# A change to a kernel

A Trainium2 kernel in Tile for eight cores. Each change is traced through the code before it is run; then its result is given, and at the end why.

## The reference

~~~python
import numpy as np
import jax
import jax.numpy as jnp
def _softmax(x, axis=-1):
    return jax.nn.softmax(x, axis=axis)
def _gelu(x):
    return jax.nn.gelu(x, approximate=True)
def _silu(x):
    return jax.nn.silu(x)
def _sigmoid(x):
    return jax.nn.sigmoid(x)
def _layernorm(x, axis=-1, eps=1e-05):
    m = jnp.mean(x, axis=axis, keepdims=True)
    v = jnp.var(x, axis=axis, keepdims=True)
    return (x - m) / jnp.sqrt(v + eps)
def _scatter_add(tgt, idx, src, axis=0):
    return tgt.at[idx].add(src)
def _segment_sum(src, seg, n):
    return jax.ops.segment_sum(src, seg, n)
kernel_name = 'mk_prb_d1_jaxref_r8_709e4a'
def setup_float32(seed: int=0):
    np.random.seed(seed)
    _w = jnp.asarray
    def _L0_attn_setup():
        import jax, jax.numpy as jnp
        import numpy as np
        B, S, D = (4, 256, 256)
        H, HD = (16, 128)
        key = jax.random.key(0)
        ks = jax.random.split(key, 5)
        sd = 1.0 / np.sqrt(D)
        return {'hidden_states': jax.random.normal(ks[0], (B, S, D), dtype=jnp.float32), 'Wq': jax.random.uniform(ks[1], (D, H * HD), jnp.float32, -sd, sd), 'Wk': jax.random.uniform(ks[2], (D, H * HD), jnp.float32, -sd, sd), 'Wv': jax.random.uniform(ks[3], (D, H * HD), jnp.float32, -sd, sd), 'Wo': jax.random.uniform(ks[4], (H * HD, D), jnp.float32, -sd, sd)}
    _L0_attn_in = _L0_attn_setup()
    def _L0_ffn_setup():
        import jax, jax.numpy as jnp
        import numpy as np
        HID = 256
        INTER = 1024
        NEXP = 8
        TOPK = 2
        EPS = 1e-05
        def _mock_fused_moe(x, selected_experts, routing_weights, expert_weight):
            y = jnp.einsum('bsh,hd->bsd', x, expert_weight)
            scale = routing_weights.sum(axis=-1, keepdims=True)
            return y * scale
        key = jax.random.key(0)
        ks = jax.random.split(key, 6)
        s = lambda fan_in: 1.0 / np.sqrt(fan_in)
        return {'hidden_states': jax.random.normal(ks[0], (4, 512, HID), dtype=jnp.float32), 'gate_w': jax.random.uniform(ks[1], (HID, NEXP), jnp.float32, -s(HID), s(HID)), 'up_w': jax.random.uniform(ks[2], (HID, INTER), jnp.float32, -s(HID), s(HID)), 'down_w': jax.random.uniform(ks[3], (INTER, HID), jnp.float32, -s(INTER), s(INTER)), 'expert_weight': jax.random.normal(ks[4], (HID, HID), dtype=jnp.float32), 'ln_gamma': jnp.ones((HID,), jnp.float32), 'ln_beta': jnp.zeros((HID,), jnp.float32)}
    _L0_ffn_in = _L0_ffn_setup()
    _d = {'L0_attn_hidden_states': _L0_attn_in['hidden_states'], 'L0_attn_Wq': _L0_attn_in['Wq'], 'L0_attn_Wk': _L0_attn_in['Wk'], 'L0_attn_Wv': _L0_attn_in['Wv'], 'L0_attn_Wo': _L0_attn_in['Wo'], 'L0_ffn_gate_w': _L0_ffn_in['gate_w'], 'L0_ffn_up_w': _L0_ffn_in['up_w'], 'L0_ffn_down_w': _L0_ffn_in['down_w'], 'L0_ffn_expert_weight': _L0_ffn_in['expert_weight'], 'L0_ffn_ln_gamma': _L0_ffn_in['ln_gamma'], 'L0_ffn_ln_beta': _L0_ffn_in['ln_beta']}
    _x0 = _d['L0_attn_hidden_states']
    _d['L0_attn_hidden_states'] = jax.random.normal(jax.random.fold_in(jax.random.key(0), 1), (4, 1024, 256), dtype=_x0.dtype)
    del _x0
    return _d
def reference_float32(L0_attn_hidden_states, L0_attn_Wq, L0_attn_Wk, L0_attn_Wv, L0_attn_Wo, L0_ffn_gate_w, L0_ffn_up_w, L0_ffn_down_w, L0_ffn_expert_weight, L0_ffn_ln_gamma, L0_ffn_ln_beta):
    def _L0_attn_ref(hidden_states, Wq, Wk, Wv, Wo):
        import jax, jax.numpy as jnp
        import numpy as np
        B, S, D = (4, 256, 256)
        H, HD = (16, 128)
        b, s, _ = hidden_states.shape
        q = (hidden_states @ Wq).reshape(b, s, H, HD).transpose(0, 2, 1, 3)
        k = (hidden_states @ Wk).reshape(b, s, H, HD).transpose(0, 2, 1, 3)
        v = (hidden_states @ Wv).reshape(b, s, H, HD).transpose(0, 2, 1, 3)
        scale = HD ** (-0.5)
        scores = jnp.einsum('bhqd,bhkd->bhqk', q, k) * scale
        causal = jnp.tril(jnp.ones((s, s), dtype=bool))
        scores = jnp.where(causal, scores, jnp.float32(-jnp.inf))
        probs = jax.nn.softmax(scores, axis=-1)
        out = jnp.einsum('bhqk,bhkd->bhqd', probs, v)
        out = out.transpose(0, 2, 1, 3).reshape(b, s, H * HD)
        return out @ Wo
    def _L0_ffn_ref(hidden_states, gate_w, up_w, down_w, expert_weight, ln_gamma, ln_beta):
        import jax, jax.numpy as jnp
        import numpy as np
        HID = 256
        INTER = 1024
        NEXP = 8
        TOPK = 2
        EPS = 1e-05
        def _mock_fused_moe(x, selected_experts, routing_weights, expert_weight):
            y = jnp.einsum('bsh,hd->bsd', x, expert_weight)
            scale = routing_weights.sum(axis=-1, keepdims=True)
            return y * scale
        residuals = hidden_states
        logits = jnp.einsum('bsh,he->bse', hidden_states, gate_w)
        routing_weights, selected_experts = jax.lax.top_k(logits, TOPK)
        h = jnp.einsum('bsh,hi->bsi', residuals, up_w)
        h = jnp.square(jax.nn.relu(h))
        shared_out = jnp.einsum('bsi,ih->bsh', h, down_w)
        moe_out = _mock_fused_moe(hidden_states, selected_experts, routing_weights, expert_weight)
        y = shared_out + moe_out
        mu = y.mean(axis=-1, keepdims=True)
        var = jnp.mean(jnp.square(y - mu), axis=-1, keepdims=True)
        return (y - mu) * jax.lax.rsqrt(var + EPS) * ln_gamma + ln_beta
    x = L0_attn_hidden_states
    xn = _layernorm(x, axis=-1)
    x = x + _L0_attn_ref(xn, L0_attn_Wq, L0_attn_Wk, L0_attn_Wv, L0_attn_Wo) + _L0_ffn_ref(xn, L0_ffn_gate_w, L0_ffn_up_w, L0_ffn_down_w, L0_ffn_expert_weight, L0_ffn_ln_gamma, L0_ffn_ln_beta)
    return x
_drawn_inputs = setup_float32
def setup_float32(seed=0):
    import zlib
    import numpy as np
    out = dict(_drawn_inputs(seed))
    spreads = {'L0_ffn_ln_gamma': (1.0, 0.2), 'L0_ffn_ln_beta': (0.0, 0.1)}
    factors = {}
    for name, (base, spread) in spreads.items():
        noise = np.random.default_rng([zlib.crc32(name.encode()), seed]).standard_normal(out[name].shape)
        drawn = base * np.exp(spread * noise) if base else spread * noise
        out[name] = jnp.asarray(drawn.astype(out[name].dtype))
    for name, factor in factors.items():
        out[name] = (out[name] * factor).astype(out[name].dtype)
    return out
def setup_inputs():
    return {k: jnp.asarray(v).astype(jnp.bfloat16) for k, v in setup_float32(0).items()}
def reference(**inputs):
    out = reference_float32(**{k: v.astype(jnp.float32) for k, v in inputs.items()})
    return jax.tree.map(lambda v: v.astype(jnp.bfloat16), out)
~~~

## The kernel

This version passes the check below.

~~~python
from contextlib import ExitStack
import concourse.bass as bass
from concourse import mybir
from concourse.libnrt import (
    PhysicalAddress,
    get_dma_mask_from_physical,
    logical_to_physical_core_id,
)
BF = mybir.dt.bfloat16
F32 = mybir.dt.float32
ACTF = mybir.ActivationFunctionType
ALU = mybir.AluOpType
POOL = mybir.EngineType.Pool
PE = mybir.EngineType.PE
DVE = mybir.EngineType.DVE
ACT = mybir.EngineType.Activation
S = 1024
NT = 8
D = 256
NH = 8
HD = 128
CH = 512
SCALE = HD ** -0.5
EPS = 1e-5
ALL = [list(range(8))]
def input_shard_spec():
    return {
        "L0_attn_hidden_states": (("core_a", "core_b"), None, None),
        "L0_attn_Wq": (None, "hbm"),
        "L0_attn_Wk": (None, "hbm"),
        "L0_attn_Wv": (None, "hbm"),
        "L0_attn_Wo": ("hbm", None),
    }
def rank0_phys(arm):
    lg, node = arm.logical, arm.node_id_4
    return logical_to_physical_core_id(lg % 128 - lg % 8, node & 1, trn_type="TRN2")
def send_to_rank0(tc, cc, sem, slot_ap, part):
    for arm in tc.SwitchCoreId([POOL]):
        target = rank0_phys(arm)
        pa = PhysicalAddress.from_phys(target)
        cc.remote_dma(
            slot_ap(arm.logical % 8), part, remote_sem=sem, pid=pa.pnc,
            routing_id=arm.pa.rid, dma_engine_mask=get_dma_mask_from_physical(arm.pa.phys, target),
        )
def wait_on_rank0(tc, cc, sem, recv):
    for arm in tc.SwitchCoreId([POOL]):
        if arm.logical % 8 == 0:
            target = rank0_phys(arm)
            total = 0
            for r in range(8):
                src = logical_to_physical_core_id(arm.logical % 128 + r, arm.node_id_4 & 1, trn_type="TRN2")
                total += bin(get_dma_mask_from_physical(src, target)).count("1")
            cc.wait_inc(sem, total, acquire=[recv])
def kernel(tc, ins, outs):
    nc = tc.nc
    x = ins["L0_attn_hidden_states"]
    out = outs[0]
    wq, wk, wv, wo = (ins["L0_attn_W" + c] for c in "qkvo")
    with ExitStack() as es:
        const = es.enter_context(tc.sbuf_pool(name="const", bufs=1))
        work = es.enter_context(tc.sbuf_pool(name="work", bufs=3))
        ps = es.enter_context(tc.psum_pool(name="ps", bufs=1))
        nc.scalar.preload_act_table_set("natural_log_exp_and_others")
        xt = const.tile([128, NT, D], BF, name="xt")
        def load_x(t):
            nc.sync.dma_start(out=xt[:, t:t + 2, :], in_=x[0, t * 128:(t + 2) * 128, :].rearrange("(t p) d -> p t d", p=128))
        def weight(eng, name, w, parts=1):
            t = const.tile([128, w.shape[0] // 128, w.shape[1]], BF, name=name)
            n = w.shape[1] // parts
            for i in range(parts):
                eng.dma_start(out=t[:, :, i * n:(i + 1) * n], in_=w[:, i * n:(i + 1) * n].rearrange("(k p) n -> p k n", p=128))
            return t
        load_x(0)
        load_x(2)
        wv_s = weight(nc.sync, "wv_s", wv, 2)
        load_x(4)
        load_x(6)
        wq_s = weight(nc.sync, "wq_s", wq)
        wk_s = weight(nc.sync, "wk_s", wk)
        pid = nc.partition_id()
        half = pid % 2
        epst = const.tile([128, 1], F32, name="epst")
        nc.vector.memset(epst[:], EPS)
        warm = const.tile([128, 512], BF, name="warm")
        nc.vector.memset(warm[:], 0.0)
        ident = const.tile([128, 128], BF, name="ident")
        nc.gpsimd.memset(ident[:], 1.0)
        nc.gpsimd.affine_select(out=ident[:], in_=ident[:], pattern=[[1, 128]], compare_op=ALU.is_equal, fill=0.0, base=0, channel_multiplier=-1)
        vaug = const.tile([128, NT, NH, 130], BF, name="vaug")
        nc.gpsimd.memset(vaug[:, :, :, 128:130], 1.0)
        resf = const.tile([128, NT, 256], BF, name="resf")
        nc.gpsimd.memset(resf[:].bitcast(F32), 0.0)
        recv0 = const.tile([128, 8, 4, 256], BF, name="recv0")
        recv1 = const.tile([128, 4, 8, 256], BF, name="recv1")
        nc.gpsimd.memset(recv0[:].bitcast(F32), 0.0)
        nc.gpsimd.memset(recv1[:].bitcast(F32), 0.0)
        cc = es.enter_context(tc.collective(replica_groups=ALL, shared_outs=[recv0[:], recv1[:]], sems=5))
        xnT = const.tile([128, 2, S], BF, name="xnT")
        xfT = const.tile([128, 2, 512], BF, name="xfT")
        qT = const.tile([128, NH, S], BF, name="qT")
        kT = const.tile([128, NH, S], BF, name="kT")
        oT = const.tile([128, NH, S], BF, name="oT")
        hT = const.tile([128, 8, 512], BF, name="hT")
        part = const.tile([128, NT, 256], BF, name="part")
        def bank(tag, dt=F32, cols=512):
            bufs = {"sp": 5, "op": 2}[tag]
            return ps.tile([128, cols], dt, name=tag, tag=tag, bufs=bufs)
        tpb = ps.tile([128, 4, 256], BF, name="tpb")
        tpn = [0]
        def tslot():
            tpn[0] += 1
            return tpb[:, tpn[0] % 4, :]
        es.enter_context(tc.manual_schedule(engines={PE, POOL, DVE, ACT}))
        cols = [0]
        def mm(o, lhsT, rhs, start, stop):
            nc.tensor.matmul(o, lhsT=lhsT, rhs=rhs, start=start, stop=stop)
            cols[0] += rhs.free_size()
        def tt(o, i, idn):
            nc.tensor.transpose(o, i, idn)
            cols[0] += 128
        late = []
        def defer(n, f):
            late.append((cols[0] + n, f))
        w_ps = bank("sp")
        def rstd_of(var_ap, r):
            nc.scalar.activation(out=r, in_=var_ap, func=ACTF.Ln, bias=epst[:])
            nc.scalar.activation(out=r, in_=r, func=ACTF.Exp, scale=-0.5)
        mvs = const.tile([128, NT, 2], F32, name="mvs")
        rss = const.tile([128, NT], F32, name="rss")
        def stats(t):
            st = work.tile([128, 6], F32, name="st", bufs=8)
            nc.vector.bn_stats(out=st[:], in_=xt[:, t, :])
            return lambda: nc.vector.bn_aggr(out=mvs[:, t, :], in_=st[:])
        def rstd(t, n):
            rstd_of(mvs[:, t:t + n, 1], rss[:, t:t + n])
        def apply(t):
            xn = work.tile([128, D], BF, name="xn", bufs=8)
            nc.vector.tensor_scalar(out=xn[:], in0=xt[:, t, :], scalar1=mvs[:, t, 0:1], scalar2=rss[:, t:t + 1], op0=ALU.subtract, op1=ALU.mult)
            return xn
        def ln_tr(t, xn):
            pt = tslot()
            for k in range(2):
                tt(pt[:, k * 128:(k + 1) * 128], xn[:, k * 128:(k + 1) * 128], ident[:])
            nc.vector.tensor_copy(out=xnT[:, :, t * 128:(t + 1) * 128], in_=pt.rearrange("p (k q) -> p k q", k=2))
        def proj_qk(w_s, dst, h, c, eng):
            p = bank("sp")
            for k in range(2):
                mm(p[:], lhsT=w_s[:, k, h * 128:(h + 1) * 128], rhs=xnT[:, k, c * CH:(c + 1) * CH], start=k == 0, stop=k == 1)
            eng(out=dst[:, h, c * CH:(c + 1) * CH], in_=p[:])
        def proj_v(t, g, eng=None):
            p = bank("sp")
            for k in range(2):
                mm(p[:], lhsT=xnT[:, k, t * 128:(t + 1) * 128], rhs=wv_s[:, k, g * 512:(g + 1) * 512], start=k == 0, stop=k == 1)
            (eng or nc.scalar.copy)(out=vaug[:, t, g * 4:(g + 1) * 4, 0:128], in_=p[:].rearrange("p (h d) -> p h d", h=4))
        def score_groups(c):
            d = 4 * c
            return [[(j, 0)] for j in range(d)] + [[(d, 0)], [(d + 1, 1), (d + 3, 3)], [(d + 2, 2)]]
        def scores(h, c, g, blocks):
            sp = bank("sp")
            pt = work.tile([128, CH], BF, name="pt", tag="pt", bufs=16)
            o = 0
            for (j, q0) in g:
                w = CH - q0 * 128
                mm(sp[:, o:o + w], lhsT=kT[:, h, j * 128:(j + 1) * 128], rhs=qT[:, h, c * CH + q0 * 128:(c + 1) * CH], start=True, stop=True)
                for q in range(q0, 4):
                    blocks[j, q] = pt[:, o + (q - q0) * 128:o + (q - q0 + 1) * 128]
                o += w
            nc.scalar.activation(out=pt[:, 0:o], in_=sp[:, 0:o], func=ACTF.Exp, scale=SCALE)
            for (j, q0) in g:
                if j >= 4 * c:
                    b = blocks[j, q0]
                    nc.gpsimd.affine_select(out=b, in_=b, pattern=[[1, 128]], compare_op=ALU.is_ge, fill=0.0, base=0, channel_multiplier=-1)
        opt = {}
        def pv(h, c, q, blocks):
            if q % 2 == 0:
                opt[h, c] = bank("op")
            op = opt[h, c][:].rearrange("p (i n) -> p i n", i=2)
            for j in range(4 * c + q + 1):
                mm(op[:, q % 2, 0:129], lhsT=blocks[j, q], rhs=vaug[:, j, h, 0:129], start=j == 0, stop=j == 4 * c + q)
            if q % 2 == 0:
                return
            rl = work.tile([128, 2], F32, name="rl")
            nc.vector.reciprocal(out=rl[:], in_=op[:, :, 128])
            ob = work.tile([128, 2, 128], BF, name="ob", bufs=4)
            nc.vector.tensor_tensor(out=ob[:], in0=op[:, :, 0:128], in1=rl[:].unsqueeze(2).broadcast_to([128, 2, 128]), op=ALU.mult)
            def tr():
                tp = tslot()
                for i in range(2):
                    tt(tp[:, i * 128:(i + 1) * 128], ob[:, i, :], ident[:])
                q0 = (4 * c + q - 1) * 128
                nc.vector.tensor_copy(out=oT[:, h, q0:q0 + 256], in_=tp)
            defer(2600, tr)
        def ffn_in(c):
            nc.vector.tensor_copy(out=xfT[:, :, c * 256:(c + 1) * 256], in_=xnT[:, :, bass.ds(c * 512 + half * 256, 256)])
        def ffn_up(c, m0):
            cs = slice(c * 256, (c + 1) * 256)
            p = bank("sp")
            for i in range(2):
                m = m0 + i
                for k in range(2):
                    mm(p[:, i * 256:(i + 1) * 256], lhsT=up_s[:, k, m * 128:(m + 1) * 128], rhs=xfT[:, k, cs], start=k == 0, stop=k == 1)
            r = work.tile([128, 512], BF, name="relu")
            nc.scalar.activation(out=r[:], in_=p[:], func=ACTF.Relu)
            r3 = r[:].rearrange("p (i n) -> p i n", i=2)
            nc.vector.tensor_tensor(out=hT[:, m0:m0 + 2, cs], in0=r3, in1=r3, op=ALU.mult)
        moes = {}
        def ffn_moe(t):
            p = bank("sp")
            for k in range(2):
                mm(p[:, 0:264], lhsT=xfT[:, k, t * 128:(t + 1) * 128], rhs=eg_s[:, k, :], start=k == 0, stop=k == 1)
            top = work.tile([128, 8], F32, name="top")
            nc.vector.max(out=top[:], in_=p[:, 256:264])
            sc = work.tile([128, 1], F32, name="sc")
            nc.vector.tensor_tensor(out=sc[:], in0=top[:, 0:1], in1=top[:, 1:2], op=ALU.add)
            moes[t] = work.tile([128, 256], F32, name="moe", bufs=4)
            nc.scalar.activation(out=moes[t][:], in_=p[:, 0:256], func=ACTF.Copy, scale=sc[:])
        def ffn_down(t):
            p = bank("sp")
            for m in range(8):
                mm(p[:, 0:256], lhsT=hT[:, m, t * 128:(t + 1) * 128], rhs=dn_s[:, m, :], start=m == 0, stop=m == 7)
            y = work.tile([128, 256], F32, name="y")
            nc.vector.tensor_tensor(out=y[:], in0=p[:, 0:256], in1=moes[t][:], op=ALU.add)
            st = work.tile([128, 6], F32, name="st2")
            mv = work.tile([128, 2], F32, name="mv2")
            nc.vector.bn_stats(out=st[:], in_=y[:])
            nc.vector.bn_aggr(out=mv[:], in_=st[:])
            r = work.tile([128, 1], F32, name="rs1")
            def norm():
                nc.vector.tensor_scalar(out=y[:], in0=y[:], scalar1=mv[:, 0:1], scalar2=r[:], op0=ALU.subtract, op1=ALU.mult)
                nc.gpsimd.tensor_tensor(out=y[:], in0=y[:], in1=gam[:], op=ALU.mult)
                nc.gpsimd.tensor_tensor(out=y[:], in0=y[:], in1=bet[:], op=ALU.add)
            defer(1500, lambda: rstd_of(mv[:, 1:2], r[:]))
            defer(2500, norm)
            defer(9000, lambda: nc.vector.tensor_tensor(out=resf[:, bass.ds((t // 2) * 4 + half * 2 + t % 2, 1), :], in0=y[:].unsqueeze(1), in1=xf[:, t:t + 1, :], op=ALU.add))
        wop = {}
        def wo_tile(t, hs, tag="sp"):
            if 0 in hs:
                wop[t] = bank(tag)
            for h in hs:
                mm(wop[t][:, 0:256], lhsT=oT[:, h, t * 128:(t + 1) * 128], rhs=wo_s[:, h, :], start=h == 0, stop=h == NH - 1)
            if NH - 1 in hs:
                nc.vector.tensor_tensor(out=part[:, t, :], in0=wop[t][:, 0:256], in1=resf[:, t, :], op=ALU.add)
        def out_tiles(t0, n, eng):
            for t in range(t0, t0 + n):
                o = work.tile([128, 4, 256], BF, name="fin", bufs=4)
                r = recv0[:, :, t, :] if t < 4 else recv1[:, t - 4, :, :]
                r = r.rearrange("p (b s) d -> p b s d", s=2)
                eng.tensor_tensor(out=o[:], in0=r[:, :, 0, :], in1=r[:, :, 1, :], op=ALU.add)
                nc.sync.dma_start(out=out[:, t * 128:(t + 1) * 128, :].rearrange("b p d -> p b d"), in_=o[:])
        def run(atom):
            atom()
            for e in list(late):
                if e[0] <= cols[0]:
                    late.remove(e)
                    e[1]()
        def flush():
            while late:
                late.pop(0)[1]()
        def mix(ss, os):
            done = 0
            for i, s in enumerate(ss):
                run(s)
                upto = (i + 1) * len(os) // len(ss)
                for o in os[done:upto]:
                    run(o)
                done = upto
        def merge(a, b):
            r, done = [], 0
            for i, o in enumerate(a):
                r.append(o)
                upto = (i + 1) * len(b) // len(a)
                r += b[done:upto]
                done = upto
            return r + b[done:]
        vcopy, acopy = nc.vector.tensor_copy, nc.scalar.copy
        P = lambda f, *a: (lambda: f(*a))
        def warm_up(n):
            for _ in range(n):
                nc.tensor.matmul(w_ps[:], lhsT=warm[:, 0:128], rhs=warm[:], start=True, stop=True)
        warm_up(8)
        g0, g1 = stats(0), stats(1)
        g0()
        g1()
        rstd(0, 2)
        g2 = stats(2)
        xn = [apply(0), apply(1)]
        ln_tr(0, xn[0])
        warm_up(1)
        ln_tr(1, xn[1])
        g3 = stats(3)
        g2()
        g3()
        rstd(2, 2)
        xn += [apply(2), apply(3)]
        proj_v(0, 0)
        proj_v(0, 1)
        ln_tr(2, xn[2])
        proj_v(1, 0)
        proj_v(1, 1)
        ln_tr(3, xn[3])
        eg_s = const.tile([128, 2, 264], BF, name="eg_s")
        nc.sync.dma_start(out=eg_s[:, :, 0:256], in_=ins["L0_ffn_expert_weight"][:, :].rearrange("(k p) n -> p k n", p=128))
        nc.sync.dma_start(out=eg_s[:, :, 256:264], in_=ins["L0_ffn_gate_w"][:, :].rearrange("(k p) n -> p k n", p=128))
        up_s = weight(nc.sync, "up_s", ins["L0_ffn_up_w"])
        dn_s = weight(nc.sync, "dn_s", ins["L0_ffn_down_w"])
        gam = const.tile([128, 256], BF, name="gam")
        bet = const.tile([128, 256], BF, name="bet")
        nc.sync.dma_start(out=gam[:], in_=ins["L0_ffn_ln_gamma"][:].partition_broadcast(128))
        nc.sync.dma_start(out=bet[:], in_=ins["L0_ffn_ln_beta"][:].partition_broadcast(128))
        wo_s = weight(nc.sync, "wo_s", wo)
        xf = const.tile([128, 4, D], BF, name="xf")
        for c in range(2):
            nc.sync.dma_start(
                out=xf[:, 2 * c:2 * c + 2, :],
                in_=x[0, bass.ds(c * 512 + half * 256, 256), :].rearrange("(t p) d -> p t d", p=128),
            )
        proj_v(2, 0)
        proj_v(2, 1)
        gs = [stats(t) for t in range(4, 8)]
        for g in gs:
            g()
        rstd(4, 4)
        xn += [apply(t) for t in range(4, 8)]
        proj_v(3, 0)
        proj_v(3, 1)
        proj_qk(wq_s, qT, 0, 0, vcopy)
        proj_qk(wk_s, kT, 0, 0, acopy)
        prev = None
        fill = [P(ln_tr, 4, xn[4]), P(ln_tr, 5, xn[5]), P(ln_tr, 6, xn[6]), P(ln_tr, 7, xn[7])]
        ffn_in(0)
        f2 = [P(ffn_up, 0, 0), P(ffn_up, 0, 2), P(ffn_up, 0, 4), P(ffn_up, 0, 6), P(ffn_moe, 0), P(ffn_moe, 1), P(ffn_down, 0), P(ffn_down, 1)]
        f3 = [P(proj_v, t, g) for t in range(4, 8) for g in range(2)]
        fill += [a for ab in zip(f3, f2) for a in ab]
        per = -(-len(fill) // NH)
        for h in range(NH):
            blocks = {}
            ss = [P(scores, h, 0, g, blocks) for g in score_groups(0)]
            nh, ncn = (h + 1, 0) if h + 1 < NH else (0, 1)
            os = [P(proj_qk, wq_s, qT, nh, ncn, vcopy), P(proj_qk, wk_s, kT, nh, ncn, acopy)]
            os += fill[h * per:(h + 1) * per]
            mix(ss, merge(os, [P(pv, h - 1, 0, q, prev) for q in range(4)] if h else []))
            prev = blocks
        ffn_in(1)
        fills = {
            2: [P(wo_tile, t, range(NH)) for t in range(0, 2)],
            3: [P(wo_tile, t, range(NH)) for t in range(2, 4)] + [lambda: send_to_rank0(tc, cc, cc.sems[0], lambda r: recv0[:, r, :, :], part[:, 0:4, :])],
            4: [P(ffn_up, 1, 0), P(ffn_up, 1, 2)],
            5: [P(ffn_up, 1, 4), P(ffn_up, 1, 6)],
            6: [P(ffn_moe, 2), P(ffn_moe, 3), P(ffn_down, 2), P(ffn_down, 3)],
        }
        fills[5] += [lambda: wait_on_rank0(tc, cc, cc.sems[0], recv0[:])]
        fills[6] = [P(out_tiles, 0, 1, nc.vector), P(ffn_moe, 2), P(ffn_moe, 3), P(out_tiles, 1, 1, nc.vector), P(ffn_down, 2), P(ffn_down, 3)]
        fills[7] = [P(out_tiles, 2, 1, nc.vector), P(out_tiles, 3, 1, nc.vector)]
        pc = (NH - 1, 0)
        for h in range(NH):
            blocks = {}
            ss = [P(scores, h, 1, g, blocks) for g in score_groups(1)]
            os = []
            if h + 1 < NH:
                os += [P(proj_qk, wq_s, qT, h + 1, 1, vcopy), P(proj_qk, wk_s, kT, h + 1, 1, vcopy)]
            os += fills.get(h, [])
            mix(ss, merge(os, [P(pv, pc[0], pc[1], q, prev) for q in range(4)]))
            prev, pc = blocks, (h, 1)
        L = range(NH - 1)
        for q in range(4):
            run(P(pv, NH - 1, 1, q, prev))
        for t in range(4, 8):
            run(P(wo_tile, t, L))
        flush()
        for t in range(4, 8):
            wo_tile(t, [NH - 1])
        for t in range(4, 8):
            send_to_rank0(tc, cc, cc.sems[t - 3], lambda r: recv1[:, t - 4, r, :], part[:, t, :])
        for t in range(4, 8):
            wait_on_rank0(tc, cc, cc.sems[t - 3], recv1[:, t - 4, :, :])
            out_tiles(t, 1, nc.vector)
~~~

## The check

Each version is built for the chip and then run in the instruction-level simulator with its race detector on. The run must end, and the outputs must be finite and agree with the reference within bounds. A version can fail by a data race, a semaphore race, a deadlock, NaN or inf, wrong values, a read of memory that it has not written, or a refusal by the build. The simulator fills memory that was never written with NaN and refuses most reads of bytes that still belong to an earlier tile. Tile gives a tile its slot at its first write; tiles of one tag take their slots in the order in which the code first writes them, while other ready work may be reordered; a deadlock over slots is found when the kernel is built. The race detector takes semaphore waits and drains, with what follows from them, as order. Queue order serves between TensorE's matmuls and transposes, except in the row-tile case below; on another engine it does not order a compute instruction's write after an earlier compute instruction's read, whatever the distance. It also counts as data races, when nothing orders them, two engines on one PSUM bank and 32-partition quadrant, reads included; two matmuls from different row tiles of one tiling mode into one bank and quadrant; and two Pool instructions in which different Q7 cores both read or both write the same 16 partitions, the cores being counted from each operand's start partition. A wait on an engine's compute instruction covers its earlier compute instructions. Most reads of SBUF or PSUM bytes last written under another tensor's name are refused, padding included.

## Change 1, to the kernel above

~~~diff
--- before.py
+++ after.py
@@ -22,6 +22,7 @@
 CH = 512
 SCALE = HD ** -0.5
 EPS = 1e-5
+CHUNKS = [(0, 4), (4, 2), (6, 2)]
 ALL = [list(range(8))]
 def input_shard_spec():
     return {
@@ -34,7 +35,7 @@
 def rank0_phys(arm):
     lg, node = arm.logical, arm.node_id_4
     return logical_to_physical_core_id(lg % 128 - lg % 8, node & 1, trn_type="TRN2")
-def send_to_rank0(tc, cc, sem, slot_ap, part):
+def send_to_rank0(tc, cc, sem, recv, slot_ap, part):
     for arm in tc.SwitchCoreId([POOL]):
         target = rank0_phys(arm)
         pa = PhysicalAddress.from_phys(target)
@@ -42,10 +43,7 @@
             slot_ap(arm.logical % 8), part, remote_sem=sem, pid=pa.pnc,
             routing_id=arm.pa.rid, dma_engine_mask=get_dma_mask_from_physical(arm.pa.phys, target),
         )
-def wait_on_rank0(tc, cc, sem, recv):
-    for arm in tc.SwitchCoreId([POOL]):
         if arm.logical % 8 == 0:
-            target = rank0_phys(arm)
             total = 0
             for r in range(8):
                 src = logical_to_physical_core_id(arm.logical % 128 + r, arm.node_id_4 & 1, trn_type="TRN2")
@@ -92,8 +90,6 @@
         nc.gpsimd.memset(resf[:].bitcast(F32), 0.0)
         recv0 = const.tile([128, 8, 4, 256], BF, name="recv0")
         recv1 = const.tile([128, 4, 8, 256], BF, name="recv1")
-        nc.gpsimd.memset(recv0[:].bitcast(F32), 0.0)
-        nc.gpsimd.memset(recv1[:].bitcast(F32), 0.0)
         cc = es.enter_context(tc.collective(replica_groups=ALL, shared_outs=[recv0[:], recv1[:]], sems=5))
         xnT = const.tile([128, 2, S], BF, name="xnT")
         xfT = const.tile([128, 2, 512], BF, name="xfT")
@@ -119,8 +115,8 @@
             nc.tensor.transpose(o, i, idn)
             cols[0] += 128
         late = []
-        def defer(n, f):
-            late.append((cols[0] + n, f))
+        def defer(n, f, key=None):
+            late.append((cols[0] + n, f, key))
         w_ps = bank("sp")
         def rstd_of(var_ap, r):
             nc.scalar.activation(out=r, in_=var_ap, func=ACTF.Ln, bias=epst[:])
@@ -153,30 +149,41 @@
                 mm(p[:], lhsT=xnT[:, k, t * 128:(t + 1) * 128], rhs=wv_s[:, k, g * 512:(g + 1) * 512], start=k == 0, stop=k == 1)
             (eng or nc.scalar.copy)(out=vaug[:, t, g * 4:(g + 1) * 4, 0:128], in_=p[:].rearrange("p (h d) -> p h d", h=4))
         def score_groups(c):
-            d = 4 * c
-            return [[(j, 0)] for j in range(d)] + [[(d, 0)], [(d + 1, 1), (d + 3, 3)], [(d + 2, 2)]]
+            t0, n = CHUNKS[c]
+            todo = [(j, max(j - t0, 0)) for j in range(t0 + n)]
+            groups = []
+            while todo:
+                g, room = [], 4
+                for b in list(todo):
+                    if n - b[1] <= room:
+                        room -= n - b[1]
+                        g.append(b)
+                        todo.remove(b)
+                groups.append(g)
+            return groups
         def scores(h, c, g, blocks):
+            t0, n = CHUNKS[c]
             sp = bank("sp")
-            pt = work.tile([128, CH], BF, name="pt", tag="pt", bufs=16)
+            pt = work.tile([128, 512], BF, name="pt", tag="pt", bufs=16)
             o = 0
             for (j, q0) in g:
-                w = CH - q0 * 128
-                mm(sp[:, o:o + w], lhsT=kT[:, h, j * 128:(j + 1) * 128], rhs=qT[:, h, c * CH + q0 * 128:(c + 1) * CH], start=True, stop=True)
-                for q in range(q0, 4):
-                    blocks[j, q] = pt[:, o + (q - q0) * 128:o + (q - q0 + 1) * 128]
+                w = (n - q0) * 128
+                mm(sp[:, o:o + w], lhsT=kT[:, h, j * 128:(j + 1) * 128], rhs=qT[:, h, (t0 + q0) * 128:(t0 + n) * 128], start=True, stop=True)
+                for q in range(q0, n):
+                    blocks[j, t0 + q] = pt[:, o + (q - q0) * 128:o + (q - q0 + 1) * 128]
                 o += w
             nc.scalar.activation(out=pt[:, 0:o], in_=sp[:, 0:o], func=ACTF.Exp, scale=SCALE)
             for (j, q0) in g:
-                if j >= 4 * c:
-                    b = blocks[j, q0]
+                if j >= t0:
+                    b = blocks[j, j]
                     nc.gpsimd.affine_select(out=b, in_=b, pattern=[[1, 128]], compare_op=ALU.is_ge, fill=0.0, base=0, channel_multiplier=-1)
         opt = {}
-        def pv(h, c, q, blocks):
+        def pv(h, q, blocks):
             if q % 2 == 0:
-                opt[h, c] = bank("op")
-            op = opt[h, c][:].rearrange("p (i n) -> p i n", i=2)
-            for j in range(4 * c + q + 1):
-                mm(op[:, q % 2, 0:129], lhsT=blocks[j, q], rhs=vaug[:, j, h, 0:129], start=j == 0, stop=j == 4 * c + q)
+                opt[h] = bank("op")
+            op = opt[h][:].rearrange("p (i n) -> p i n", i=2)
+            for j in range(q + 1):
+                mm(op[:, q % 2, 0:129], lhsT=blocks[j, q], rhs=vaug[:, j, h, 0:129], start=j == 0, stop=j == q)
             if q % 2 == 0:
                 return
             rl = work.tile([128, 2], F32, name="rl")
@@ -187,9 +194,8 @@
                 tp = tslot()
                 for i in range(2):
                     tt(tp[:, i * 128:(i + 1) * 128], ob[:, i, :], ident[:])
-                q0 = (4 * c + q - 1) * 128
-                nc.vector.tensor_copy(out=oT[:, h, q0:q0 + 256], in_=tp)
-            defer(2600, tr)
+                nc.vector.tensor_copy(out=oT[:, h, (q - 1) * 128:(q + 1) * 128], in_=tp)
+            defer(2600, tr, (h, (q - 1, q)))
         def ffn_in(c):
             nc.vector.tensor_copy(out=xfT[:, :, c * 256:(c + 1) * 256], in_=xnT[:, :, bass.ds(c * 512 + half * 256, 256)])
         def ffn_up(c, m0):
@@ -236,17 +242,22 @@
         def wo_tile(t, hs, tag="sp"):
             if 0 in hs:
                 wop[t] = bank(tag)
+            for e in list(late):
+                if e[2] and e[2][0] in hs and t in e[2][1]:
+                    late.remove(e)
+                    e[1]()
             for h in hs:
                 mm(wop[t][:, 0:256], lhsT=oT[:, h, t * 128:(t + 1) * 128], rhs=wo_s[:, h, :], start=h == 0, stop=h == NH - 1)
             if NH - 1 in hs:
                 nc.vector.tensor_tensor(out=part[:, t, :], in0=wop[t][:, 0:256], in1=resf[:, t, :], op=ALU.add)
-        def out_tiles(t0, n, eng):
-            for t in range(t0, t0 + n):
-                o = work.tile([128, 4, 256], BF, name="fin", bufs=4)
+        def out_tile(t):
+            with tc.If(pid == 0):
                 r = recv0[:, :, t, :] if t < 4 else recv1[:, t - 4, :, :]
                 r = r.rearrange("p (b s) d -> p b s d", s=2)
-                eng.tensor_tensor(out=o[:], in0=r[:, :, 0, :], in1=r[:, :, 1, :], op=ALU.add)
-                nc.sync.dma_start(out=out[:, t * 128:(t + 1) * 128, :].rearrange("b p d -> p b d"), in_=o[:])
+                for b in (0, 2):
+                    o = work.tile([128, 2, 256], BF, name="fin", bufs=4)
+                    nc.vector.tensor_tensor(out=o[:], in0=r[:, b:b + 2, 0, :], in1=r[:, b:b + 2, 1, :], op=ALU.add)
+                    nc.sync.dma_start(out=out[b:b + 2, t * 128:(t + 1) * 128, :].rearrange("b p d -> p b d"), in_=o[:])
         def run(atom):
             atom()
             for e in list(late):
@@ -265,6 +276,8 @@
                     run(o)
                 done = upto
         def merge(a, b):
+            if not a:
+                return b
             r, done = [], 0
             for i, o in enumerate(a):
                 r.append(o)
@@ -325,52 +338,57 @@
         proj_v(3, 1)
         proj_qk(wq_s, qT, 0, 0, vcopy)
         proj_qk(wk_s, kT, 0, 0, acopy)
-        prev = None
-        fill = [P(ln_tr, 4, xn[4]), P(ln_tr, 5, xn[5]), P(ln_tr, 6, xn[6]), P(ln_tr, 7, xn[7])]
-        ffn_in(0)
+        def send(k):
+            if k == 0:
+                send_to_rank0(tc, cc, cc.sems[0], recv0[:], lambda r: recv0[:, r, :, :], part[:, 0:4, :])
+            else:
+                t = k + 3
+                send_to_rank0(tc, cc, cc.sems[k], recv1[:, t - 4, :, :], lambda r: recv1[:, t - 4, r, :], part[:, t, :])
+        fill = [P(ln_tr, t, xn[t]) for t in range(4, 8)]
         f2 = [P(ffn_up, 0, 0), P(ffn_up, 0, 2), P(ffn_up, 0, 4), P(ffn_up, 0, 6), P(ffn_moe, 0), P(ffn_moe, 1), P(ffn_down, 0), P(ffn_down, 1)]
         f3 = [P(proj_v, t, g) for t in range(4, 8) for g in range(2)]
         fill += [a for ab in zip(f3, f2) for a in ab]
-        per = -(-len(fill) // NH)
+        fills = {}
+        for i, f in enumerate(fill):
+            fills.setdefault((0, i * NH // len(fill)), []).append(f)
         for h in range(NH):
-            blocks = {}
-            ss = [P(scores, h, 0, g, blocks) for g in score_groups(0)]
-            nh, ncn = (h + 1, 0) if h + 1 < NH else (0, 1)
-            os = [P(proj_qk, wq_s, qT, nh, ncn, vcopy), P(proj_qk, wk_s, kT, nh, ncn, acopy)]
-            os += fill[h * per:(h + 1) * per]
-            mix(ss, merge(os, [P(pv, h - 1, 0, q, prev) for q in range(4)] if h else []))
-            prev = blocks
-        ffn_in(1)
-        fills = {
-            2: [P(wo_tile, t, range(NH)) for t in range(0, 2)],
-            3: [P(wo_tile, t, range(NH)) for t in range(2, 4)] + [lambda: send_to_rank0(tc, cc, cc.sems[0], lambda r: recv0[:, r, :, :], part[:, 0:4, :])],
-            4: [P(ffn_up, 1, 0), P(ffn_up, 1, 2)],
-            5: [P(ffn_up, 1, 4), P(ffn_up, 1, 6)],
-            6: [P(ffn_moe, 2), P(ffn_moe, 3), P(ffn_down, 2), P(ffn_down, 3)],
-        }
-        fills[5] += [lambda: wait_on_rank0(tc, cc, cc.sems[0], recv0[:])]
-        fills[6] = [P(out_tiles, 0, 1, nc.vector), P(ffn_moe, 2), P(ffn_moe, 3), P(out_tiles, 1, 1, nc.vector), P(ffn_down, 2), P(ffn_down, 3)]
-        fills[7] = [P(out_tiles, 2, 1, nc.vector), P(out_tiles, 3, 1, nc.vector)]
-        pc = (NH - 1, 0)
-        for h in range(NH):
-            blocks = {}
-            ss = [P(scores, h, 1, g, blocks) for g in score_groups(1)]
-            os = []
+            c = 0 if h + 1 < NH else 1
+            fills.setdefault((0, h), []).insert(0, P(proj_qk, wq_s, qT, (h + 1) % NH, c, vcopy))
+            fills[0, h].insert(2, P(proj_qk, wk_s, kT, (h + 1) % NH, c, acopy))
             if h + 1 < NH:
-                os += [P(proj_qk, wq_s, qT, h + 1, 1, vcopy), P(proj_qk, wk_s, kT, h + 1, 1, vcopy)]
-            os += fills.get(h, [])
-            mix(ss, merge(os, [P(pv, pc[0], pc[1], q, prev) for q in range(4)]))
-            prev, pc = blocks, (h, 1)
+                fills[1, h] = [P(proj_qk, wq_s, qT, h + 1, 1, vcopy), P(proj_qk, wk_s, kT, h + 1, 1, acopy)]
+        for i in range(4):
+            fills[1, 2 + i].append(P(wo_tile, i, range(NH)))
+        fills[1, 6] += [P(ffn_in, 1), P(send, 0)]
+        fills[1, 7] = [P(ffn_up, 1, 0), P(ffn_up, 1, 2)]
+        fills[2, 0] = [P(ffn_up, 1, 4), P(ffn_up, 1, 6)]
+        fills[2, 1] = [P(ffn_moe, 2), P(ffn_moe, 3)]
+        fills[2, 2] = [P(ffn_down, 2), P(ffn_down, 3)]
+        fills[2, 3] = [P(out_tile, 0), P(wo_tile, 4, range(NH)), P(out_tile, 1)]
+        fills[2, 4] = [P(out_tile, 2), P(wo_tile, 5, range(NH)), P(out_tile, 3)]
+        fills[2, 5] = [P(send, 1), P(send, 2)]
+        ffn_in(0)
+        prev = None
+        for c, (t0, n) in enumerate(CHUNKS):
+            for h in range(NH):
+                blocks = {}
+                ss = [P(scores, h, c, g, blocks) for g in score_groups(c)]
+                pvs = []
+                if prev:
+                    pvs = [P(pv, prev[0], q, prev[2]) for q in range(*prev[1])]
+                mix(ss, merge(fills.get((c, h), []), pvs))
+                prev = (h, (t0, t0 + n), blocks)
+        for q in range(*prev[1]):
+            run(P(pv, NH - 1, q, prev[2]))
         L = range(NH - 1)
-        for q in range(4):
-            run(P(pv, NH - 1, 1, q, prev))
-        for t in range(4, 8):
+        for t in (6, 7):
             run(P(wo_tile, t, L))
         flush()
-        for t in range(4, 8):
+        for t in (6, 7):
             wo_tile(t, [NH - 1])
-        for t in range(4, 8):
-            send_to_rank0(tc, cc, cc.sems[t - 3], lambda r: recv1[:, t - 4, r, :], part[:, t, :])
-        for t in range(4, 8):
-            wait_on_rank0(tc, cc, cc.sems[t - 3], recv1[:, t - 4, :, :])
-            out_tiles(t, 1, nc.vector)
+        out_tile(4)
+        out_tile(5)
+        send(3)
+        send(4)
+        out_tile(6)
+        out_tile(7)
~~~

### Trace

1. The diff in order.
- `CHUNKS` replaces two 4-tile chunks by (0,4), (4,2), (6,2).
- `send_to_rank0` absorbs `wait_on_rank0`: Pool queue, `cc.sems[0..4]`.
- The zero memsets of `recv0` and `recv1` go.
- `defer` gains a `key`; late entries become triples.
- `score_groups`, `scores` and `pv` are re-indexed: `sp` and `op` banks, tag `pt`, `blocks[j, q]` with absolute q.
- `tr` carries the key (head, tile pair), and `wo_tile` forces matching late entries.
- `out_tiles` becomes `out_tile` under `tc.If(pid == 0)`: `fin` is halved, with two DMAs.
- `merge` returns b for an empty a.
- The main loop and its fills are rescheduled; `wo_tile` 4 and 5 move into chunk 2, and the sends are regrouped.

2. Send and wait. Does the total still match? Every core issues one `remote_dma` per sem to rank 0. Rank 0's arm then sums the mask bits over its eight sources, itself included, exactly as the removed function did; `target` is already set in that arm. Uses are `send(0)` on sems[0] through `send(4)` on sems[4], five sems, each once. Rank 0's Pool now stalls inside `send(1)` until every peer has sent tile 4. The peers never wait for data from rank 0, so no cycle of such waits forms.

3. Removed memsets. Who writes `recv0` before `r[:, b:b + 2, 0, :]` is read? On rank 0, the eight slots `recv0[:, r, :, :]`, each [128, 4, 256], cover the tile, and `wait_inc(... acquire=[recv])` precedes `out_tile(0)` in code. `recv1[:, t - 4, r, :]` likewise covers each t. The other cores would read unwritten bytes, but `tc.If(pid == 0)` keeps them out. How the builder places a tile first named in `shared_outs` is not printed; no fault is shown.

4. `score_groups`. Chunk 0: widths 4, 3, 2, 1 give [0], [1,3], [2]. Chunk 1: [0,1], [2,3], [(4,0),(5,1)]. Chunk 2: [0,1], [2,3], [4,5], [(6,0),(7,1)], at most 512 columns, one bank. For block (5,1), o = 256, w = 128 and `blocks[5, 5]` is `pt[:, 256:384]`; the triangular mask falls on `blocks[j, j]`. `pv` with q = 5 reads `blocks[0..5, 5]`, all set. At most about 8 `pt` tiles live across two heads, under 16.

5. PSUM. 5 `sp`, 2 `op` and 1 `tpb` make 8 banks, unchanged. At the tail only `wo_tile` 6 and 7 hold `sp` banks open. `opt[h]` is renewed at each even q, and the pair is consumed at odd q before the next.

6. `oT` for `wo_tile`. Is a transpose still pending when it is read? For t = 0 at (1,2), head 7's chunk 0 `pv` ran in (1,0), and any entry still late with tile t in its key is forced first. For t = 4 at (2,3), head 7's chunk 1 `pv` ran in (2,0). For 6 and 7, `flush()` precedes the last head. The key mechanism covers `oT`, and only `oT`.

7. `resf` for `wo_tile`. Its last line adds `resf[:, t, :]`. The writer is `defer(9000, ...)` in `ffn_down`, with no key, so `e[2]` is None and `wo_tile` does not force it. It writes tile `(t // 2) * 4 + half * 2 + t % 2`. Does 9000 columns elapse in each case?

8. First pair: `ffn_down(0)` and `(1)` are fill entries 17 and 19 of 20, so heads 6 and 7 of chunk 0. After `ffn_down(1)`, (1,0) gives scores 1408, two projections 2048, chunk 0 `pv` 10·129 = 1290 and transposes of 256: 5002. (1,1) gives 1408 + 2048 + 11·129 = 1419, and 512: 5387. The sum is near 10389, above 9000, before (1,2) begins. `run` fires the entry after the crossing atom, so tiles 0 to 3 read a written `resf`.

9. Second pair: `ffn_down(2)` and `(3)` are in `fills[2, 2]`, and `wo_tile` 4 is in `fills[2, 3]`. Head 2 of chunk 2 has four groups of 512, 512, 512 and 384 columns. The merged list is down(2), pv 6, down(3), pv 7, one after each group. From the end of `ffn_down(2)`: group 512, pv 6 7·129 = 903, group 512, down(3) 8·256 = 2048, group 384, pv 7 8·129 = 1032: 5391. Head 1's transpose falls due here too: 256 more, 5647.

10. Head 3: the merged list is out 0, wo 4, pv 6, out 1, pv 7, and `mix` places wo 4 after the second group. Two groups add 1024: 6671 columns, short of 9000. Inside the atom the eight matmuls count 2048 more, but `run` examines `late` only after the atom returns. So the add into `part[:, 4, :]` is issued before the write of `resf[4]` on cores with half = 0.

11. Could the dependency tracker turn this round? It follows the order in which instructions are traced: here read first, write later, so the write waits for the read. What the read finds is the Pool memset's zeros, so nothing is NaN, unwritten or unordered.

12. Tile 5: `ffn_down(3)` to `wo_tile` 5 at (2,4). 384 + 1032, then head 3's 1920 + 1935 + 2048 plus 256 for a transpose, then two groups of 1024: 8599. That is short of 9000 as well, so tile 5 loses its addend too on half = 0. Tiles 6 and 7, on half = 1, come after more columns and a `flush()`.

13. Effect. `resf` holds the normalised feed-forward result plus x. The odd core of a pair never writes its tiles 4 and 5, so the even core is their only source. Rank 0 sums the pair, and output rows 512 to 767 of all four batches keep attention only, missing terms of order 1.

14. `out_tile`. `fin` is [128, 2, 256] BF, 1 KiB per slot, on VectorE from SBUF, and its DMA goes on sync, all legal. The sends of tiles 4 and 5 follow their adds in code, so they ship the short `part`.

15. Weighing. The missing addend follows from column counts that no schedule changes, and every value stays finite. The unseen treatment of `tc.If` and `shared_outs` leaves a small chance of an earlier refusal. The forecast is finite but wrong values in sequence tiles 4 and 5.

Verdict before the run: it gives wrong values (chance of passing: 4 in 100).

### Result

The version gave wrong values.

~~~text
AssertionError: relative error 4.987624e-01 > 2e-2
assert 0.4987623764064985 < 0.02
~~~

## Trying a fix

Steps 7 and 10 to 12 found it. Losing `resf` in two of eight tiles predicts about sqrt(2/8) = 0.5, beside the message's 4.987624e-01 > 2e-2. The repair must trace the keyless write before `wo_tile` reads; a key does this without another column count.

~~~diff
--- before.py
+++ after.py
@@ -238,5 +238,6 @@
             defer(1500, lambda: rstd_of(mv[:, 1:2], r[:]))
             defer(2500, norm)
-            defer(9000, lambda: nc.vector.tensor_tensor(out=resf[:, bass.ds((t // 2) * 4 + half * 2 + t % 2, 1), :], in0=y[:].unsqueeze(1), in1=xf[:, t:t + 1, :], op=ALU.add))
+            g = (t // 2) * 4 + t % 2
+            defer(9000, lambda: nc.vector.tensor_tensor(out=resf[:, bass.ds(g + half * 2, 1), :], in0=y[:].unsqueeze(1), in1=xf[:, t:t + 1, :], op=ALU.add), (NH - 1, (g, g + 2)))
         wop = {}
         def wo_tile(t, hs, tag="sp"):
~~~

`wo_tile` 4 and 5 now issue the matching `resf` add before reading, for either value of `half`. The keyless `rstd_of` and `norm` entries fall due after 1500 and 2500 columns, well inside the 6671 and 8599 counted, so `y` is already normalised. No tile or bank is added. The error size leaves little room for a second large value fault; a small one or a late check remains the risk. Chance of passing: 92 in 100.

The patched version passed the check.

The patched version passes the printed check, which bears out the restored order; nothing was run on a chip. The patch cures the fault. It gives up part of the 9000-column delay for the adds of the second pair, for tiles 6 and 7 too on `half = 1` cores. The `rstd_of` and `norm` entries still have no key and rest on 1500 and 2500 columns, the next place to mend.

## Why change 1 failed

The deciding rule is that dependencies follow the order in which the code issues the accesses: a read traced before a write takes the older bytes. It comes from the tracker's access history, so added waits cannot restore an addend whose write is issued late.

In the first kernel the same deferral was safe: tiles 4 to 7 got their `resf` add in `wo_tile(t, [NH - 1])`, after `flush()`. A chip would be harmed too, since the emitted program itself adds zeros.

The trace in hindsight. Steps 7 to 12 decided it, and the counts 5391, 5647, 6671 and 8599 recompute. Two statements are false.

Step 2: "Rank 0's Pool now stalls inside `send(1)`". By default `cc.wait_inc` executes nothing and holds no engine; later accesses to the buffers in `acquire=` wait.

Step 9: "Head 1's transpose falls due here too". In (2,2) the transpose due is head 0's, deferred by its `pv` 7 at the end of (2,1); head 1's falls due in (2,3). The 256 columns stand.

The runs settle the doubts of steps 3 and 15 about `shared_outs` and `tc.If`: the failing version reached a comparison and the patched version passed. No second fault showed.

To carry over. When a rescheduling moves a consumer of deferred work, count the columns from each deferral to the start of the atom that reads its result, and check that the forcing test covers every buffer read, not only the one it was written for; a zeroed buffer turns a late add into finite wrong values.
